# A change to a kernel

A Trainium2 kernel in raw Bass. Each change is traced through the code before it is run; then its result is given, and at the end why.

## The inputs

The reference program's inputs, by name, type and shape:

~~~text
x: float32 [512, 512]
src: int32 [16384]
dst: int32 [16384]
edge_type_4: int32 [16384]
edge_weight: float32 [16384]
L0_gnn_W: float32 [512, 512]
L0_gnn_b: float32 [512]
L0_gnn_diffusion_weights: float32 [4]
L1_gnn_W_self: float32 [512, 512]
L1_gnn_b_self: float32 [512]
L1_gnn_W_rel: float32 [4, 512, 512]
L1_gnn_b_rel: float32 [4, 512]
L1_gnn_ln1_g: float32 [512]
L1_gnn_ln1_b: float32 [512]
L1_gnn_ln2_g: float32 [512]
L1_gnn_ln2_b: float32 [512]
L1_gnn_W_ffn1: float32 [512, 1024]
L1_gnn_b_ffn1: float32 [1024]
L1_gnn_W_ffn2: float32 [1024, 512]
L1_gnn_b_ffn2: float32 [512]
L2_gnn_weight: float32 [512, 512]
L2_gnn_bias: float32 [512]
L3_gnn_Wl1: float32 [512, 512]
L3_gnn_bl1: float32 [512]
L3_gnn_Wr1: float32 [512, 512]
L3_gnn_Wl2: float32 [512, 512]
L3_gnn_bl2: float32 [512]
L3_gnn_Wr2: float32 [512, 512]
~~~

## The kernel

This version passes the check below. Parts that the changes do not touch are left out, as marked.

~~~python
from contextlib import ExitStack
import concourse.bass as bass
from concourse import mybir
F32 = mybir.dt.float32
F32R = mybir.dt.float32r
BF16 = mybir.dt.bfloat16
F16 = mybir.dt.float16
I32 = mybir.dt.int32
ALU = mybir.AluOpType
ACT = mybir.ActivationFunctionType
AX = mybir.AxisListType
PE, DVE = mybir.EngineType.PE, mybir.EngineType.DVE
P = 128
N = 512
D = 512
E = 16384
R = 4
NT = N // P
KT = D // P
# ... lines 20 to 25 left out
COLS = DB + TAIL
# ... lines 27 to 34 left out
OUT_R = R + 1
# ... lines 36 to 38 left out
HOPS = 3
HALF = N // 2
PRODUCTS = 7
STEPS = 8
SUMS = 4
GROUPS = 4
RELS = R + 1
AHEAD = 3
ADDS = 8
assert N == D and E % P == 0 and CH == P and NT * R * WIDE <= P and NT * OUT_R * COLS <= 512
def gnn_program(nc, x_in, src_in, dst_in, typ_in, wgt_in, w0_in, b0_in, dw_in, wself_in, bself_in, wrel_in, brel_in,
                g1_in, be1_in, g2_in, be2_in, wf1_in, bf1_in, wf2_in, bf2_in, w2_in, b2_in,
                wl1_in, bl1_in, wr1_in, wl2_in, bl2_in, wr2_in, out):
    with ExitStack() as keep:
        def sem(name):
            return keep.enter_context(nc.semaphore(name))
# ... lines 55 to 60 left out
        banks = keep.enter_context(nc.psum_tensor("bank", [P, 8, 512], F32))
# ... lines 62 to 71 left out
        h_t = sb("h_t", [P, KT, N], F32)
        with ExitStack() as between:
            spare = between.enter_context(nc.sbuf_tensor("spare", [P, 3 * NT * N], F32))
# ... lines 75 to 78 left out
        with ExitStack() as between:
            own_out = between.enter_context(nc.sbuf_tensor("own_out", [P, NT, D], F32))
# ... lines 81 to 84 left out
        b0 = sb("b0", [P, D], F32)
        dw = sb("dw", [P, HOPS + 1], F32)
        dw_sum = sb("dw_sum", [P, 1], F32)
        b0_loaded, dw_loaded, acc_ready = sem("b0_loaded"), sem("dw_loaded"), sem("acc_ready")
        steps_summed = sem("steps_summed")
        built, early_kept, late_kept = sem("built"), sem("early_kept"), sem("late_kept")
        proj_out, hi_ready, lo_ready, sym_ready = sem("proj_out"), sem("hi_ready"), sem("lo_ready"), sem("sym_ready")
        block = keep.enter_context(nc.Block())
        tails, block_out = build_matrices(nc, sem, sb, block, wall, x, ident, ones, eye, eps, slow_flag, load_flag, banks, psum, slots, h, h_t,
                       both_ways, bias, inv_cnt, hi[0], lo[0], cnt_b, b0, dw, dw_sum, b0_loaded, dw_loaded, acc_ready, steps_summed, built, early_kept, late_kept,
                       proj_out, hi_ready, lo_ready, sym_ready, x_in, src_in, dst_in, typ_in, wgt_in, w0_in, b0_in)
        run_blocks(nc, sem, block, wall, tails, late_kept, block_out, x, ident, ones, eye, eps, load_flag, psum, slots, h, h_t, spare, adj, cnt_r, own_out, both_ways, bias,
# ... lines 97 to 100 left out
def build_matrices(nc, sem, sb, block, wall, x, ident, ones, eye, eps, slow_flag, load_flag, banks, psum, slots, h, h_t,
# ... lines 102 to 118 left out
    if True:
# ... lines 120 to 125 left out
        iota_i, zeros = in_both(I32, N), in_both(BF16, N)
# ... lines 127 to 133 left out
        in_slots = carver(8 * KT * D, slots[:].rearrange("p a n -> p (a n)"))
# ... lines 135 to 138 left out
        in_slow = carver(8 * KT * D, slots[:].rearrange("p a n -> p (a n)"))
        slow_src, slow_key, slow_iota = in_slow(BF16, N), in_slow(BF16, 1 + V, N), in_slow(F16, R, N)
        slow_src_t, slow_key_t, slow_parts = in_slow(F32, CH), in_slow(F32, CH), in_slow(F32, V, CH)
        dst_loaded, src_loaded, typ_loaded, wgt_loaded = (sem(f"{n}_loaded") for n in ("dst", "src", "typ", "wgt"))
# ... lines 143 to 150 stand in the diff
        var_ready, std_ready, shift_ready, h_ready = sem("var0_ready"), sem("std0_ready"), sem("shift0_ready"), sem("h0_ready")
        t_ready, t_out, proj_ready = sem("h0_t_ready"), sem("h0_t_out"), sem("proj_ready")
# ... lines 153 to 170 left out
        def _(sp):
# ... lines 172 to 175 left out
            sp.dma_start(w0[:, 0:KT // 2, :], halves[0]).then_inc(w0_loaded[0], 16)
            sp.dma_start(x[:, 1, :], x_in[P:2 * P, :]).then_inc(x_loaded[1], 16)
            sp.dma_start(w0[:, KT // 2:KT, :], halves[1]).then_inc(w0_loaded[1], 16)
            for t in range(2, NT):
                sp.dma_start(x[:, t, :], x_in[t * P:(t + 1) * P, :]).then_inc(x_loaded[t], 16)
# ... lines 181 to 189 stand in the diff
                      allow_small_or_imprecise_dtypes=True).then_inc(const_ready, 1)
            pool.memset(eps[:], EPS).then_inc(const_ready, 1)
# ... lines 192 to 198 stand in the diff
                               pattern=[[-1, 2 * N - P]], channel_multiplier=1).then_inc(eye_set, 1)
        @block.scalar
        def _(act):
            act.dma_start(e_int[:, 1, :], src_in.rearrange(chunked, e=P)).then_inc(src_loaded, 16)
            act.dma_start(e_int[:, 2, :], typ_in.rearrange(chunked, e=P)).then_inc(typ_loaded, 16)
            act.wait_ge(const_ready, 2)
            act.activation(eps_root, eps[:], ACT.Sqrt)
            def empty(t):
                act.wait_ge(t_ready, t + 1)
                act.activation(h_t[:, :, t * P:(t + 1) * P], t_bank[t % 2].rearrange("p (k n) -> p k n", k=KT),
                               ACT.Copy).then_inc(t_out, 1)
            def keep_projection(m):
                act.wait_ge(proj_ready, m + 1)
                act.activation(hi0[:, m, :], proj_bank[m], ACT.Copy).then_inc(hi_ready, 1)
                act.activation(h[:, m, :], proj_bank[m], ACT.Copy).then_inc(proj_out, 1)
# ... lines 214 to 216 left out
            def normalise(t):
                act.wait_ge(shift_ready, t + 1)
                act.activation(h[:, t, :], x[:, t, :], ACT.Relu, bias=shift[:, t:t + 1], scale=rstd[:, t:t + 1])\
                    .then_inc(h_ready, 1)
            root(0)
            act.wait_ge(keys_t_ready, 1)
            act.activation(keys_t, keys_bank[:, 0:3 * P].rearrange("p (a c) -> p a c", a=3), ACT.Copy).then_inc(keys_out, 1)
# ... lines 224 to 239 left out
            def keep_block(b):
                act.wait_ge(chunk_done, closes(b) + 1)
                act.activation(wall[:, :, :, b * DB:(b + 1) * DB].rearrange("p r t d -> p t r d"),
                               block_of(b)[:, :, :, 0:DB], ACT.Copy).then_inc(block_out, 1)
                if b == NB - 1:
                    return
                act.activation(tails[:, :, :, b, :].rearrange("p r t d -> p t r d"),
                               block_of(b)[:, :, :, DB:COLS], ACT.Copy).then_inc(block_out, 1)
# ... lines 248 to 255 left out
        def _(dve):
            links = [0]
            def link(*steps):
                for ins in steps:
                    links[0] += 1
                    ins.then_inc(chain_sem, 1)
                dve.wait_ge(chain_sem, links[0])
# ... lines 263 to 272 left out
            base, bank_of, col_of = e_int[:, 0, 0:1], base_i[:, 1:2], base_i[:, 2:3]
# ... lines 274 to 286 left out
            dve.wait_ge(const_ready, 1)
# ... lines 288 to 308 left out
            dve.wait_ge(const_ready, 4)
# ... lines 310 to 369 left out
            def split_projection(m):
                dve.wait_ge(proj_out, m + 1)
                dve.tensor_tensor(lo0[:, m, :], h[:, m, :], hi0[:, m, :].bitcast(F32), ALU.subtract).then_inc(lo_ready, 1)
            at_branch = links[0]
            with dve.If_eq(slow, 0):
                types = chunks(keys_t[:, 2, :], 0, slice(0, CH // 2)).unsqueeze(2).broadcast_to([P, CH // 2, R, 2])
                kinds = pair_iota[:, 0:R, :].unsqueeze(1).broadcast_to([P, CH // 2, R, 2])
                dve.tensor_tensor(typ_hot, types, kinds, ALU.is_equal).then_inc(typ_set, 1)
                count_hot(0, WHOLE)
                moments(2)
                dve.wait_ge(typ_set, 1)
                for v in range(V):
                    by = chunks(parts[:, v, :], 0, slice(0, CH // 2)).unsqueeze(2).broadcast_to([P, CH // 2, R, 2])
                    dve.tensor_tensor(typ_wgt[:, v], typ_hot, by, ALU.mult).then_inc(typ_set, 1)
# ... lines 384 to 389 left out
                dve.wait_ge(typ_set, 1 + V)
# ... lines 391 to 397 left out
                link(add_tails(FULL_TAILS, NB // 4 * 3 - FULL_TAILS, slice(R, OUT_R)))
                keep_early_counts()
                split_projection(0)
                link(add_tails(NB // 4 * 3, 5, slice(R, OUT_R)))
                dve.tensor_copy(cnt_b[:, :, last][:, :, 0:P - 2 * DB], wall[:, R, :, N - P:N - 2 * DB]).then_inc(late_kept, 1)
                keep_last_counts()
            with dve.If_ne(slow, 0):
# ... lines 405 to 407 left out
                moments(3)
# ... lines 409 to 415 stand in the diff
                dve.wait_ge(parts_ready, 1)
                link(dve.tensor_copy(slow_parts, parts))
                dve.wait_ge(slow_t_ready, 2)
                link(dve.tensor_copy(slow_src_t, keys_bank[:, 0:P]))
                link(dve.tensor_copy(slow_key_t, keys_bank[:, P:2 * P]))
# ... lines 421 to 441 left out
                link(dve.memset(tails, 0.0))
# ... lines 443 to 445 left out
            dve.wait_ge(eye_set, 2)
        @block.tensor
        def _(pe):
# ... lines 449 to 455 stand in the diff
            for i in range(3):
# ... lines 457 to 462 left out
            pe.wait_ge(const_ready, 3)
# ... lines 464 to 466 left out
            def fill_h(t):
                pe.wait_ge(h_ready, t + 1)
                if t >= 2:
                    pe.wait_ge(t_out, t - 1)
                for k in range(KT):
                    ins = pe.transpose(t_bank[t % 2][:, k * P:(k + 1) * P], h[:, t, k * P:(k + 1) * P], ident[:])
                ins.then_inc(t_ready, 1)
# ... lines 474 to 481 left out
            for m in range(NT):
                pe.wait_ge(t_out, m + 1)
                for k in range(KT):
                    if m == 0 and k % (KT // 2) == 0:
                        pe.wait_ge(w0_loaded[k // (KT // 2)], 16)
# ... lines 487 to 502 left out
            def chunk(c, at):
                s, a, j = c // G % RING, c % G // 2, c % 2
                place = flat[:, bass.ds(at, NT * OUT_R * COLS)].rearrange("p (h r d) -> p h r d", h=NT, r=OUT_R)
# ... lines 506 to 556 left out
            def tile(t):
                return slice(t * P, (t + 1) * P)
# ... lines 559 to 562 left out
            pe.wait_ge(eye_set, 2)
# ... lines 564 to 578 left out
H_REL, H_FFN, H_SAGE1, H_SAGE2 = range(4)
FFN_TILES = [2, 0, 3, 1]
FILLS = [(what, t) for what in (H_REL, H_FFN, H_SAGE1, H_SAGE2) for t in (FFN_TILES if what == H_FFN else range(NT))]
B = 32
QB = P // B
def use_of(what, t):
    return FILLS.index((what, t))
def ffn_place(t):
    return FFN_TILES.index(t)
def run_blocks(nc, sem, block, wall, tails, late_kept, block_out, x, ident, ones, eye, eps, load_flag, psum, slots, h, h_t, spare, adj, cnt_r, own_out, both_ways, bias,
               inv_cnt, hi, lo, b0, dw, dw_sum, b0_loaded, dw_loaded, acc_ready, steps_summed, built, proj_out, hi_ready, lo_ready, sym_ready, dw_in, wself_in, bself_in, wrel_in, brel_in,
               g1_in, be1_in, g2_in, be2_in, wf1_in, bf1_in, wf2_in, bf2_in, w2_in, b2_in,
               wl1_in, bl1_in, wr1_in, wl2_in, bl2_in, wr2_in, out):
    with ExitStack() as ctx:
        def sb(name, shape, dt):
            return ctx.enter_context(nc.sbuf_tensor(name, shape, dt))
        def place(n, k=KT):
            return slots[:, n:n + k // KT, :].rearrange("p a (k n) -> p (a k) n", k=KT)
        wself, wrel = place(1), [place(2 + r) for r in range(R)]
        side = [slice(0, HALF), slice(HALF, N)]
        pair = [slice(0, 2), slice(2, NT)]
        in_spare = spare[:].rearrange("p (a k n) -> p a k n", k=2, n=HALF)
# ... lines 601 to 607 stand in the diff
        wf1 = spare[:, 0:KT * F1].rearrange("p (k n) -> p k n", k=KT)
        wf2 = place(4, GT)
        hid = place(6, GT)
        w2 = spare[:, KT * N:2 * KT * N].rearrange("p (k n) -> p k n", k=KT)
        P1, P2, P6, P7, P5, P4, P3 = range(PRODUCTS)
        SAGE_ORDER = [[P1, P2, P6, P7, P5, P4, P3], [P1, P6, P2, P7, P5, P4, P3]]
# ... lines 614 to 619 left out
        narrow = [row[:, side[i]].rearrange("p (k n) -> p k n", k=2) for row in (b0[:], both_ways[:, 0, :], both_ways[:, 1, :]) for i in range(2)]
# ... lines 621 to 648 left out
        dw_inv = sb("dw_inv", [P, HOPS, NT], F32)
# ... lines 650 to 655 left out
        rel_weight, rel_bias, rel_out = [wself] + wrel, [bself] + brel, [own_out[:]] + msg
# ... lines 657 to 665 left out
        TO_REL, MID, OUT_FFN, TO_GCN, TO_SAGE = range(5)
        NORMS = 5
# ... lines 668 to 670 left out
        h_ready = [sem(f"h_ready{n}") for n in range(NORMS)]
        t_ready, t_out = sem("t_ready"), sem("t_out")
        counts_kept, cnt_add, cnt_ready, cnt_t_ready, adj_ready = sem("counts_kept"), sem("cnt_add"), sem("cnt_ready"), sem("cnt_t_ready"), sem("adj_ready")
        inv_row_ready, deg_ready, deg_root_ready, wgt_deg_ready, wgt_deg_out = (
# ... lines 675 to 680 stand in the diff
            sem("msg_ready"), sem("msg_out"), sem("agg_ready"), sem("agg_out"))
        up_ready, up_out, up_sum, up_s_ready = sem("up_ready"), sem("up_out"), sem("up_sum"), sem("up_s_ready")
        down_ready, down_out = sem("down_ready"), sem("down_out")
        gcn_hi, last_lo, gcn_lo, near_ready, even_near_out, odd_near_out, gcn_ready, gcn_out = (
            sem("gcn_hi"), sem("last_lo"), sem("gcn_lo"), sem("near_ready"), sem("even_near_out"), sem("odd_near_out"), sem("gcn_ready"), sem("gcn_out"))
# ... lines 686 to 689 left out
        turned = [sem(f"turned{q}") for q in range(4)]
        chain_sem = sem("run_chain")
        main, t_bank, cnt_bank, misc_bank = psum[0:4], psum[4:6], psum[6], psum[7]
        hop_bank = [None, psum[4:8], psum[0:4], psum[4:8]]
        deg_bank = psum[6]
        gcn_bank = [psum[6], psum[7], psum[0], psum[1]]
# ... lines 696 to 723 left out
        def _(sp):
# ... lines 725 to 753 left out
            sp.dma_start(w2, tiled(w2_in)).then_inc(w2_loaded, 16)
# ... lines 755 to 758 left out
            sp.dma_start(out[N - P:N, side[0]], x[:, NT - 1, side[0]]).then_inc(out_stored, 16)
            sp.wait_ge(out_stored, 16 * (NT + 1))
        @block.gpsimd
        def _(pool):
# ... lines 763 to 774 left out
            def combine_messages(r):
# ... lines 776 to 779 left out
                pool.wait_ge(agg_msg_ready, SUMS * r + 1)
                pool.tensor_tensor(t2, b22, t1, ALU.subtract).then_inc(agg_msg_ready, 1)
                pool.tensor_tensor(b12, b22, b12, ALU.subtract).then_inc(agg_msg_ready, 1)
                pool.wait_ge(agg_msg_ready, SUMS * r + 2)
# ... lines 784 to 796 left out
            pool.wait_ge(acc_ready, NT)
# ... lines 798 to 801 left out
                pool.dma_start(wgt_sum[:], wall[:, r], accum_op=ALU.add).then_inc(wgt_add, 16)
# ... lines 803 to 808 stand in the diff
            pool.wait_ge(hop_ready, HOPS * NT)
# ... lines 810 to 841 left out
            def combine_own(layer):
# ... lines 843 to 845 left out
                pool.wait_ge(turned[wl], KT)
                pool.wait_ge(turned[wr], KT)
# ... lines 848 to 858 left out
            def base(layer, p):
# ... lines 860 to 877 left out
            def split_scaled(t):
                pool.wait_ge(gcn_hi, t + 1)
                pool.wait_ge(h_ready[TO_GCN], t + 1)
# ... lines 881 to 886 left out
            for t in range(NT):
                pool.wait_ge(h_ready[TO_SAGE], t + 1)
# ... lines 889 to 896 left out
        def _(act):
# ... lines 898 to 900 left out
            def root_by_degree(t):
                act.wait_ge(var_ready[TO_GCN], t + 1)
                act.activation(std[:, t:t + 1], mean_var[:, t, 1:2], ACT.Sqrt, bias=eps_deg[:, t:t + 1], scale=out_deg[:, t:t + 1])\
                    .then_inc(std_ready[TO_GCN], 1)
            def norm_relu(n, t):
                act.wait_ge(shift_ready[n], t + 1)
                act.activation(h[:, t, :], x[:, t, :], ACT.Relu, bias=shift[:, t:t + 1], scale=rstd[:, t:t + 1])\
                    .then_inc(h_ready[n], 1)
            def empty(use, to, how=ACT.Copy):
# ... lines 910 to 912 left out
            def empty_h(what, t):
                empty(use_of(what, t), h_t[:, :, t * P:(t + 1) * P], ACT.Relu if what == H_SAGE2 else ACT.Copy)
            act.wait_ge(steps_summed, 1)
            act.wait_ge(b0_loaded, 16)
            act.activation(b0[:], b0[:], ACT.Copy, scale=dw_sum[:]).then_inc(bias_weighed, 1)
            act.wait_ge(inv_row_ready, 1)
            for i in range(1, HOPS):
                for m in range(NT):
# ... lines 921 to 926 stand in the diff
                empty_h(H_REL, t)
            act.wait_ge(own_added, 16)
            act.wait_ge(built, 2)
            for t in range(NT):
                act.activation(cnt_r[:, t, :], count[t], ACT.Copy).then_inc(counts_kept, 1)
            def empty_ffn(t):
                at = ffn_place(t)
                empty(use_of(H_FFN, t), h_t[:, :, at * P:(at + 1) * P])
            def keep_up(i):
                act.wait_ge(up_ready, i + 1)
                act.activation(hid[:, NT + i, side[0]], first_bank[i][:, side[0]], ACT.Copy).then_inc(up_out, 1)
            def bend_first(i):
                act.wait_ge(up_ready, NT + i + 1)
                act.activation(hid[:, i, side[0]], first_bank[i][:, side[0]], ACT.Gelu, bias=bf1[:, i:i + 1]).then_inc(up_out, 1)
            def bend_rest(i):
                act.wait_ge(up_sum, up_sums(i, 4))
                act.activation(hid[:, i, side[1]], hid[:, i, side[1]], ACT.Gelu, bias=bf1[:, i:i + 1]).then_inc(up_out, 1)
# ... lines 944 to 964 left out
            def adjacency(t):
                act.wait_ge(cnt_t_ready, t + 1)
                act.activation(adj[:, t, :], (misc_bank if t % 2 else cnt_bank)[:], ACT.Copy).then_inc(adj_ready, 1)
# ... lines 968 to 978 left out
            def keep_near(k):
                act.wait_ge(near_ready, k + 1)
                act.activation(h_t[:, k, :], main[k][:], ACT.Copy).then_inc(even_near_out, 1)
            keep_near(0)
            keep_near(2)
            def keep_first(layer, p):
                act.wait_ge(sage_ready[layer], made(p, P1))
                act.activation(sage_rows[p][0], sage_bank[p][0][:], ACT.Copy).then_inc(first_kept, 1)
            def keep_upper(layer, p):
                act.wait_ge(sage_ready[layer], made(p, P2))
                act.activation(hi[layer][:, 2 * p, :], sage_bank[p][0][:], ACT.Copy).then_inc(out_hi, 1)
            def keep_lower(layer, p):
                act.wait_ge(lower_out, 2 * layer + p + 1)
                act.activation(hi[layer][:, 2 * p + 1, :], sage_rows[p][3], ACT.Copy).then_inc(out_hi, 1)
            root(TO_SAGE, 0)
            norm_relu(TO_SAGE, 0)
# ... lines 995 to 1002 stand in the diff
            norm_relu(TO_SAGE, 3)
            for layer in range(2):
                what = (H_SAGE1, H_SAGE2)[layer]
                if layer == 1:
                    empty_h(what, 0)
                    empty_h(what, 1)
                    keep_first(1, 0)
                empty_h(what, 2)
                keep_upper(layer, 0)
                empty_h(what, 3)
# ... lines 1013 to 1017 left out
            act.dma_start(out[N - P:N, side[1]], x[:, NT - 1, side[1]]).then_inc(out_stored, 16)
        @block.vector
        def _(dve):
            links = [0]
            def link(ins):
                links[0] += 1
                ins.then_inc(chain_sem, 1)
                dve.wait_ge(chain_sem, links[0])
# ... lines 1026 to 1045 left out
            def weigh_projection(m):
                dve.scalar_tensor_tensor(h[:, m, :], h[:, m, :], dw[:, 0:1], b0[:], ALU.mult, ALU.add).then_inc(acc_ready, 1)
# ... lines 1048 to 1051 left out
            link(dve.tensor_scalar(inv_row[:], row_sum[:], 1.0, None, ALU.max))
            dve.reciprocal(inv_row[:], inv_row[:]).then_inc(inv_row_ready, 1)
            dve.wait_ge(inv_row_ready, 1)
            for i in range(HOPS):
                link(dve.tensor_scalar(dw_inv[:, i, :], inv_row[:], dw[:, i + 1:i + 2], None, ALU.mult))
            dve.wait_ge(bias_weighed, 1)
# ... lines 1058 to 1064 stand in the diff
                for m in range(NT):
                    dve.wait_ge(hi_ready, i * NT + m + 1)
                    dve.scalar_tensor_tensor(lo[i % 2][:, m, :], hop_bank[i][m][:], inv_row[:, m:m + 1],
                                             hi[i % 2][:, m, :].bitcast(F32), ALU.mult, ALU.subtract).then_inc(lo_ready, 1)
                    if m > 0:
                        add_hop(i, m - 1)
                if i == 1:
                    add_hop(i, NT - 1)
            def rel_parts(q):
                return [bank[:].rearrange("p (k n) -> p k n", k=2) for bank in rel_bank[q]]
            def rel_sides(q):
                return [rel_bias[q][:, side[j]].unsqueeze(1).broadcast_to([P, 2, HALF]) for j in range(2)]
            def keep_right(q):
                dve.wait_ge(rel_rows_loaded, 16 * RELS)
                dve.wait_ge(msg_ready, rel_made(q, P1))
                dve.tensor_tensor(quarter(rel_out[q], 0, 1), rel_parts(q)[0], rel_sides(q)[1], ALU.add).then_inc(msg_out, 1)
# ... lines 1081 to 1096 stand in the diff
            dve.tensor_tensor(s1, a21, a22, ALU.add).then_inc(node_s_ready, 1)
            dve.wait_ge(node_s_ready, 1)
# ... lines 1099 to 1102 left out
            def weight_block(r, j, i):
                return wall[:, r, pair[i], side[j]]
            def sum_weights(r, n):
                a11, a12, a21, a22 = (weight_block(r, j, i) for j in range(2) for i in range(2))
                s1, s2, s4 = agg_s[r]
                if n == 0:
                    dve.wait_ge(wgt_add, 16 * (r + 1))
                else:
                    dve.wait_ge(agg_s_ready, SUMS * r + n)
                if n == 0:
                    ins = dve.tensor_tensor(s1, a21, a22, ALU.add)
                elif n == 1:
                    ins = dve.tensor_tensor(s2, s1, a11, ALU.subtract)
                elif n == 2:
                    ins = dve.tensor_tensor(a21, a11, a21, ALU.subtract)
# ... lines 1118 to 1136 stand in the diff
                dve.wait_ge(msg_ready, rel_made(q, P6))
                dve.wait_ge(msg_out, rel_step(q, 1))
                dve.tensor_tensor(c12, p6, c12, ALU.add).then_inc(msg_out, 1)
                sum_within(q, 1)
                dve.wait_ge(msg_ready, rel_made(q, P7))
                dve.wait_ge(msg_out, rel_step(q, 2))
                dve.tensor_tensor(c22, p74, c12, ALU.add).then_inc(msg_out, 1)
                sum_within(q, 2)
# ... lines 1145 to 1147 left out
                if q == RELS - 1:
                    dve.wait_ge(cnt_ready, 1)
# ... lines 1150 to 1155 stand in the diff
                dve.tensor_tensor(c21, c21, step, ALU.add).then_inc(msg_out, 1)
                dve.wait_ge(msg_ready, rel_made(q, P3))
                dve.tensor_tensor(c12, p53, c12, ALU.add).then_inc(msg_out, 1)
            dve.wait_ge(msg_ready, PRODUCTS * RELS)
            for n in range(SUMS):
                sum_weights(R - 1, n)
            dve.wait_ge(wgt_deg_ready, 1)
            link(dve.tensor_scalar(in_degs[:], deg_bank[:, 0:2 * NT], 1.0, None, ALU.max))
            dve.reciprocal(inv_degs[:], in_degs[:]).then_inc(wgt_deg_out, 1)
            def norm_ffn(t):
                moments(MID, t, h[:, t, :])
                affine_norm(MID, t, h[:, t, :], g1, be1, h[:, t, :]).then_inc(h_ready[MID], 1)
            def out_degrees():
                for t in range(NT):
                    ins = dve.scalar_tensor_tensor(linked[:, t, :], count[t], 0.0, eye_of(t), ALU.is_gt, ALU.add, accum_out=out_deg[:, t:t + 1])
                link(ins)
# ... lines 1172 to 1208 left out
            def turn(q, k):
                dve.wait_ge(sage_loaded[q], 16 * QB)
                raw = sage_raw[q].rearrange("p a n -> p (a n)").rearrange("p (o c t) -> p t o c", t=KT, c=B)
                dve.transpose(sage(q, k).rearrange("p (o c) -> p o c", c=B), raw[:, k]).then_inc(turned[q], 1)
            def upper_sum(i):
# ... lines 1214 to 1216 left out
                dve.tensor_tensor(first, up_bank[i % 2][0][:, side[0]], first, ALU.add).then_inc(up_sum, 1)
            def lower_sums(i):
# ... lines 1219 to 1221 left out
                dve.tensor_tensor(last, up_bank[i % 2][1][:, side[0]], first, ALU.add).then_inc(up_sum, 1)
                dve.wait_ge(up_sum, up_sums(i, 2))
                dve.tensor_tensor(last, up_bank[i % 2][2][:, side[0]], last, ALU.add).then_inc(up_sum, 1)
            def last_sums(i):
                first = hid[:, NT + i, side[0]]
                dve.wait_ge(up_ready, up_made(i, 4))
                dve.tensor_tensor(hid[:, i, side[1]], up_bank[i % 2][2][:, side[0]], first, ALU.add).then_inc(up_sum, 1)
                dve.wait_ge(up_ready, up_made(i, 5))
                dve.tensor_tensor(first, up_bank[i % 2][1][:, side[0]], first, ALU.add).then_inc(up_sum, 1)
# ... lines 1231 to 1264 left out
            for m in range(NT):
# ... lines 1266 to 1271 left out
                else:
                    for i, bank in enumerate((main[m], psum[4])):
                        dve.wait_ge(down_ready, m + i + 1)
                        dve.tensor_tensor(h[:, m, side[i]], bank[:, side[i]], h[:, m, side[i]], ALU.add).then_inc(down_out, 1)
# ... lines 1276 to 1285 left out
                link(dve.tensor_scalar(h[:, m, :], x[:, m, :], rstd[:, m:m + 1], shift[:, m:m + 1], ALU.mult, ALU.add))
# ... lines 1287 to 1289 left out
            for k in (1, 3):
                dve.wait_ge(near_ready, k + 1)
                dve.tensor_copy(h_t[:, k, :], main[k][:]).then_inc(odd_near_out, 1)
            for k in range(2, KT):
                turn(3, k)
            dve.wait_ge(inv_root_ready, 1)
            def sum_nodes(layer, p):
                a11, a12, a21, a22 = (h_t[:, pair[i], (2 * p + j) * P:(2 * p + j + 1) * P] for j in range(2) for i in range(2))
                s1, s2, s4 = sage_s[p]
                made_so_far = SUMS * (2 * layer + p)
                dve.wait_ge(t_out, use_of((H_SAGE1, H_SAGE2)[layer], 2 * p + 1) + 1)
                dve.tensor_tensor(s1, a21, a22, ALU.add).then_inc(sage_s_ready, 1)
                dve.wait_ge(sage_s_ready, made_so_far + 1)
                dve.tensor_tensor(s2, s1, a11, ALU.subtract).then_inc(sage_s_ready, 1)
                dve.tensor_tensor(a21, a11, a21, ALU.subtract).then_inc(sage_s_ready, 1)
# ... lines 1305 to 1318 stand in the diff
                dve.tensor_tensor(lo[layer][:, 2 * p, :], sage_bank[p][0][:], hi[layer][:, 2 * p, :].bitcast(F32), ALU.subtract)\
# ... lines 1320 to 1324 left out
            for layer in range(2):
                own = (h, x)[layer]
                if layer == 1:
                    sum_nodes(layer, 0)
                for p in range(2):
# ... lines 1330 to 1339 left out
                    dve.wait_ge(sage_ready[layer], made(p, P7))
# ... lines 1341 to 1365 left out
        def _(pe):
            slow = load_flag(pe, PE)
            def fill(use, blocks):
# ... lines 1369 to 1373 left out
            def fill_h(what, t, ready):
                pe.wait_ge(ready, (ffn_place(t) if what == H_FFN else t) + 1)
                spread = h[:, t, :].rearrange("p (c t) -> p t c", t=KT)
                fill(use_of(what, t), [spread[:, k] if what in (H_SAGE1, H_SAGE2) else h[:, t, k * P:(k + 1) * P] for k in range(KT)])
            def transposed(what, t):
                pe.wait_ge(t_out, use_of(what, t) + 1)
# ... lines 1380 to 1383 left out
            def tile(t):
                return slice(t * P, (t + 1) * P)
# ... lines 1386 to 1396 left out
            for i in range(1, HOPS + 1):
# ... lines 1398 to 1403 left out
                if i == HOPS:
                    pe.wait_ge(acc_ready, (i - 1) * NT)
# ... lines 1406 to 1409 left out
                for m, s in order:
# ... lines 1411 to 1414 left out
                    else:
                        pe.wait_ge(lo_ready, 1 if i == 1 else (i - 2) * NT + s + 2)
# ... lines 1417 to 1419 left out
                for m in range(2, NT):
                    for s in range(NT):
                        if (i, m, s) == (HOPS, NT - 1, 2):
                            fill_h(H_REL, 0, h_ready[TO_REL])
                        hop(m, s)
            a11, a12, a21, a22 = (quarter(h_t, j, i) for i in range(2) for j in range(2))
            s1, s2, s4 = node_s
            def half_product(bank, left, right, m, fresh):
                for k in range(2):
                    ins = pe.matmul(bank[:, m * HALF:(m + 1) * HALF], left[:, k, tile(m)], right[:, k, :],
# ... lines 1430 to 1437 left out
                    ins.then_inc(msg_ready, 1)
# ... lines 1439 to 1445 stand in the diff
            first_half(0, 0)
            first_half(1, 0)
            fill_h(H_REL, 1, h_ready[TO_REL])
# ... lines 1449 to 1453 left out
            fill_h(H_REL, 2, h_ready[TO_REL])
# ... lines 1455 to 1457 left out
            fill_h(H_REL, 3, h_ready[TO_REL])
            second(2)
            for q, n in REL_SEQ[2 * AHEAD:]:
# ... lines 1461 to 1463 left out
                if (q, n) == (RELS - 1, P1):
# ... lines 1465 to 1506 left out
            def agg_product(p, n, r):
                place = [(0, 0), (0, 1), (1, 0), (2, 1), (2, 0), (3, 0), (3, 1)][n]
# ... lines 1509 to 1519 left out
            for r in range(R):
                for n in range(PRODUCTS):
# ... lines 1522 to 1525 left out
                    if of_sums[n]:
                        pe.wait_ge(agg_s_ready, SUMS * r + of_sums[n])
                    if of_parts[n]:
                        pe.wait_ge(agg_msg_ready, SUMS * r + of_parts[n])
# ... lines 1530 to 1621 left out
            for q in range(NT):
                pe.wait_ge(adj_ready, NT + q + 1)
                if q < NT - 1:
                    pe.wait_ge(gcn_lo, q + 1)
                    for k in range(KT):
# ... lines 1627 to 1629 left out
                else:
                    pe.wait_ge(gcn_hi, NT)
                    for k in range(KT):
                        near(k, q, (hi,))
                    pe.wait_ge(last_lo, 1)
# ... lines 1635 to 1648 stand in the diff
                s1, s2, s4 = sage_s[p]
                t1, t2, t4 = sage_t[layer]
                left, right = {P1: (a11, b11), P2: (a12, b21), P6: (s2, t2), P7: (a21, b12), P5: (s1, t1), P4: (a22, t4), P3: (s4, b22)}[n]
                into = sage_bank[p][{P1: 0, P2: 0, P6: 1, P7: 2, P4: 2, P5: 3, P3: 3}[n]]
                for k in range(2):
# ... lines 1654 to 1659 stand in the diff
                for n in SAGE_ORDER[p]:
                    if (layer, p) == (0, 0) and n in (P6, P7, P5):
                        pe.wait_ge(gcn_out, 2 + (P6, P7, P5).index(n))
                    if n == P2:
                        pe.wait_ge(first_kept, so_far + 1)
                    elif n == P6:
                        pe.wait_ge(sage_s_ready, summed + 2)
                        pe.wait_ge(wide_t_ready, 2 * (SUMS * layer + 2))
                    elif n == P7:
                        pe.wait_ge(sage_s_ready, summed + 3)
                        pe.wait_ge(wide_t_ready, 2 * (SUMS * layer + 3))
                        if p == 1 and layer == 0:
                            pe.wait_ge(sage_sum, 1)
                    elif n == P4:
                        pe.wait_ge(sage_sum, 2 * so_far + 2)
                        pe.wait_ge(wide_t_ready, 2 * (SUMS * layer + 4))
                    elif n == P3:
                        pe.wait_ge(sage_s_ready, summed + 4)
# ... lines 1678 to 1686 stand in the diff
                        pe.wait_ge(out_lo, NT * layer + q + 1)
                    for part in (hi[layer], lo[layer]):
# ... lines 1689 to 1692 left out
            def means(layer, exact):
                for m in range(NT):
                    if m == 0:
                        pe.wait_ge(own_sum, 4 * layer + 2)
                    if (layer, m) == (1, NT - 1):
                        mean(layer, m, exact, main[m], side[0])
                        mean(layer, m, exact, psum[4], side[1])
                    else:
                        mean(layer, m, exact, main[m], slice(0, N))
                    if layer == 0 and m >= 2:
# ... lines 1703 to 1718 stand in the diff
                pe.wait_ge(sage_sum, 4 * layer + 4)
                pe.wait_ge(counts_kept, NT)
# ... lines 1721 to 1743 left out
~~~

## The check

Each version is built for the chip and then run in the instruction-level simulator with its race detector on. The run must end, and the outputs must be finite and agree with the reference within bounds. A version can fail by a data race, a semaphore race, a deadlock, NaN or inf, wrong values, a read of memory that it has not written, or a refusal by the build. The simulator fills memory that was never written with NaN and refuses most reads of bytes that still belong to an earlier tile. The race detector takes semaphore waits and drains, with what follows from them, as order. Queue order serves between TensorE's matmuls and transposes, except in the row-tile case below; on another engine it does not order a compute instruction's write after an earlier compute instruction's read, whatever the distance. It also counts as data races, when nothing orders them, two engines on one PSUM bank and 32-partition quadrant, reads included; two matmuls from different row tiles of one tiling mode into one bank and quadrant; and two Pool instructions in which different Q7 cores both read or both write the same 16 partitions, the cores being counted from each operand's start partition. A wait on an engine's compute instruction covers its earlier compute instructions. Most reads of SBUF or PSUM bytes last written under another tensor's name are refused, padding included.

## Change 1, to the kernel above

~~~diff
--- before.py
+++ after.py
@@ -143,8 +143,8 @@
         x_loaded = [sem(f"x{t}_loaded") for t in range(NT)]
         w0_loaded = [sem(f"w0{half}_loaded") for half in range(2)]
         const_set, ident_ready, const_ready = sem("const_set"), sem("ident_ready"), sem("const_ready")
-        zeros_set, typ_set = sem("zeros_set"), sem("typ_set")
-        eye_set, iota_ready = sem("eye_set"), sem("iota_ready")
+        typ_set = sem("typ_set")
+        eye_set = sem("eye_set")
         keys_ready, keys_t_ready, keys_out = sem("keys_ready"), sem("keys_t_ready"), sem("keys_out")
         plan_in, plan_t_ready, plan_ready = sem("plan_in"), sem("plan_t_ready"), sem("plan_ready")
         parts_ready, chain_sem = sem("parts_ready"), sem("build_chain")
@@ -181,9 +181,9 @@
             sp.dma_start(b0[:], b0_in.partition_broadcast(P)).then_inc(b0_loaded, 16)
         @block.gpsimd
         def _(pool):
-            pool.memset(zeros, 0.0).then_inc(zeros_set, 1)
+            pool.memset(zeros, 0.0).then_inc(const_set, 1)
             pool.memset(ident[:], 0.0).then_inc(const_set, 1)
-            pool.wait_ge(const_set, 1)
+            pool.wait_ge(const_set, 2)
             pool.affine_select(out=ident[:], in_=ident[:], compare_op=ALU.not_equal, fill=1.0, base=0,
                                pattern=[[-1, P]], channel_multiplier=1).then_inc(ident_ready, 1)
             pool.iota(due, pattern=[[0, 1]], base=0, channel_multiplier=PACE,
@@ -192,7 +192,7 @@
             pool.memset(ones[:], 1.0).then_inc(const_ready, 1)
             pool.iota(pair_iota, pattern=[[1, P], [0, 2]], base=0, channel_multiplier=0,
                       allow_small_or_imprecise_dtypes=True).then_inc(const_ready, 1)
-            pool.iota(iota_i, pattern=[[1, N]], base=0, channel_multiplier=0).then_inc(iota_ready, 1)
+            pool.iota(iota_i, pattern=[[1, N]], base=0, channel_multiplier=0).then_inc(const_ready, 1)
             pool.memset(eye[:], 0.0).then_inc(eye_set, 1)
             pool.wait_ge(eye_set, 1)
             pool.affine_select(out=eye[:], in_=eye[:], compare_op=ALU.not_equal, fill=1.0, base=N - P,
@@ -409,7 +409,7 @@
                 scale_and_shift(3)
                 dve.tensor_copy(e_f32[:, 0, :], src).then_inc(slow_in, 1)
                 dve.scalar_tensor_tensor(e_f32[:, 1, :], typ, float(N), dst, ALU.mult, ALU.add).then_inc(slow_in, 1)
-                dve.wait_ge(iota_ready, 1)
+                dve.wait_ge(const_ready, 5)
                 link(dve.tensor_copy(slow_iota[:, 0, :], iota_i))
                 for r in range(1, R):
                     link(dve.tensor_scalar(slow_iota[:, r, :], slow_iota[:, 0, :], float(r * N), None, ALU.add))
@@ -449,7 +449,7 @@
             def spin(n):
                 for _ in range(n):
                     pe.matmul(psum[7], zeros[:, 0:P], zeros, start=True, stop=True)
-            pe.wait_ge(zeros_set, 1)
+            pe.wait_ge(const_set, 1)
             spin(8)
             pe.wait_ge(ident_ready, 1)
             pe.wait_ge(keys_ready, 3)
@@ -601,7 +601,7 @@
         in_slot = slots[:, 0, :].rearrange("p (a k n) -> p a k n", k=2, n=HALF)
         rel_t = [[in_slot[:, i] for i in range(3)]] + [[in_spare[:, 3 * (r % 2) + i] for i in range(3)] for r in range(R)]
         node_s = [in_spare[:, 6 + i] for i in range(3)]
-        bias_step = b0[:, 0:HALF]
+        bias_step = [b0[:, 0:HALF], b0[:, HALF:N]]
         def quarter(of, rows, columns):
             return of[:, pair[rows], side[columns]]
         msg = [place(6), place(7), place(0), place(1)]
@@ -675,6 +675,7 @@
             sem("inv_row_ready"), sem("deg_ready"), sem("deg_root_ready"), sem("wgt_deg_ready"), sem("wgt_deg_out"))
         inv_root_ready = sem("inv_root_ready")
         hop_ready, bias_weighed = sem("hop_ready"), sem("bias_weighed")
+        last_scaled, last_added = sem("last_scaled"), sem("last_added")
         rel_t_ready, node_s_ready = sem("rel_t_ready"), sem("node_s_ready")
         agg_s_ready, agg_msg_ready = sem("agg_s_ready"), sem("agg_msg_ready")
         msg_ready, msg_out, agg_ready, agg_out = (
@@ -803,6 +804,9 @@
             pool.wait_ge(hop_ready, 2 * NT)
             pool.dma_start(wgt_sum[:], wall[:, 0]).then_inc(wgt_add, 16)
             pool.dma_start(cnt_sum[:], wall[:, R, 0:2, :]).then_inc(cnt_add, 16)
+            pool.wait_ge(last_scaled, 1)
+            pool.wait_ge(acc_ready, 2 * NT)
+            pool.tensor_tensor(h[:, NT - 1, :], h[:, NT - 1, :], b0[:], ALU.add).then_inc(last_added, 1)
             add_weights(1)
             pool.wait_ge(cnt_add, 16)
             pool.dma_start(cnt_sum[:], wall[:, R, 2:4, :], accum_op=ALU.add).then_inc(cnt_add, 16)
@@ -921,6 +925,8 @@
                     act.wait_ge(hop_ready, (i - 1) * NT + m + 1)
                     act.activation(hi[i % 2][:, m, :], hop_bank[i][m][:], ACT.Copy, scale=inv_row[:, m:m + 1])\
                         .then_inc(hi_ready, 1)
+            act.wait_ge(acc_ready, NT)
+            act.activation(b0[:], hop_bank[HOPS - 1][NT - 1][:], ACT.Copy, scale=dw_inv[:, HOPS - 2, NT - 1:NT]).then_inc(last_scaled, 1)
             for t in range(NT):
                 root(TO_REL, t)
                 norm_relu(TO_REL, t)
@@ -995,8 +1001,8 @@
             root(TO_SAGE, 1)
             empty_h(H_SAGE1, 0)
             norm_relu(TO_SAGE, 1)
+            empty_h(H_SAGE1, 1)
             root(TO_SAGE, 2)
-            empty_h(H_SAGE1, 1)
             norm_relu(TO_SAGE, 2)
             keep_first(0, 0)
             root(TO_SAGE, 3)
@@ -1058,7 +1064,10 @@
             for m in range(NT):
                 weigh_projection(m)
             def add_hop(i, m):
-                dve.wait_ge(acc_ready, HOPS * NT + 1 if (i, m) == (HOPS, NT - 1) else (i - 1) * NT + m + 1)
+                if (i, m) == (HOPS, NT - 1):
+                    dve.wait_ge(last_added, 1)
+                else:
+                    dve.wait_ge(acc_ready, (i - 1) * NT + m + 1)
                 dve.scalar_tensor_tensor(h[:, m, :], hop_bank[i][m][:], dw_inv[:, i - 1, m:m + 1], h[:, m, :], ALU.mult, ALU.add)\
                     .then_inc(acc_ready, 1)
             for i in range(1, HOPS):
@@ -1081,16 +1090,18 @@
             for m in range(NT):
                 dve.wait_ge(hop_ready, (HOPS - 1) * NT + m + 1)
                 add_hop(HOPS, m)
-                dve.wait_ge(acc_ready, HOPS * NT + m + (0 if m == 0 else 1))
+                dve.wait_ge(acc_ready, HOPS * NT + m)
                 link(dve.scalar_tensor_tensor(x[:, m, :], h[:, m, :], 0.0, x[:, m, :], ALU.max, ALU.add))
                 moments(TO_REL, m, x[:, m, :])
                 scale_and_shift(TO_REL, m)
-                if m == 0:
-                    add_hop(HOPS - 1, NT - 1)
                 if m == 2:
                     keep_right(0)
                     keep_right(1)
             keep_right(2)
+            def make_step(q):
+                link(dve.tensor_tensor(bias_step[q % 2], rel_bias[q][:, side[0]], rel_bias[q][:, side[1]], ALU.subtract))
+            make_step(0)
+            make_step(1)
             a11, a12, a21, a22 = (quarter(h_t, j, i) for i in range(2) for j in range(2))
             s1, s2, s4 = node_s
             dve.wait_ge(t_out, use_of(H_REL, NT - 1) + 1)
@@ -1118,19 +1129,21 @@
                 else:
                     ins = dve.tensor_tensor(s4, a12, s2, ALU.subtract)
                 ins.then_inc(agg_s_ready, 1)
-            def sum_within(q, n):
-                if q >= 3:
-                    sum_weights(q - 2, n)
-                elif q == (0 if n == 0 else 1):
-                    sum_weights(0, n)
+            FIRST_SUMS = {(0, 4): 0, (1, 2): 1, (1, 3): 2, (2, 1): 3}
+            def sum_within(q, place):
+                if q >= AHEAD and place < SUMS:
+                    sum_weights(q - 2, place)
+                elif (q, place) in FIRST_SUMS:
+                    sum_weights(0, FIRST_SUMS[q, place])
             for q in range(RELS):
                 c11, c12, c21, c22 = (quarter(rel_out[q], i, j) for i in range(2) for j in range(2))
                 p16, p6, p74, p53 = rel_parts(q)
                 left, right = rel_sides(q)
-                step = bias_step.unsqueeze(1).broadcast_to([P, 2, HALF])
+                step = bias_step[q % 2].unsqueeze(1).broadcast_to([P, 2, HALF])
                 if q > 0:
                     dve.wait_ge(msg_out, rel_step(q - 1, STEPS))
-                link(dve.tensor_tensor(bias_step, rel_bias[q][:, side[0]], rel_bias[q][:, side[1]], ALU.subtract))
+                if q >= 2:
+                    make_step(q)
                 if q >= AHEAD:
                     keep_right(q)
                 sum_within(q, 0)
@@ -1150,6 +1163,7 @@
                 sum_within(q, 3)
                 dve.wait_ge(msg_ready, rel_made(q, P2))
                 dve.tensor_tensor(c11, p16, left, ALU.add).then_inc(msg_out, 1)
+                sum_within(q, 4)
                 dve.wait_ge(msg_ready, rel_made(q, P4))
                 dve.tensor_tensor(c21, p74, c12, ALU.add).then_inc(msg_out, 1)
                 dve.wait_ge(msg_out, rel_step(q, 6))
@@ -1305,14 +1319,14 @@
                 dve.wait_ge(sage_s_ready, made_so_far + 2)
                 dve.tensor_tensor(s4, a12, s2, ALU.subtract).then_inc(sage_s_ready, 1)
             for m in range(NT):
+                if m == NT - 1:
+                    sum_nodes(0, 0)
                 dve.wait_ge(gcn_ready, m + 1)
                 dve.wait_ge(gcn_biased, m + 1)
                 dve.scalar_tensor_tensor(x[:, m, :], gcn_bank[m][:], inv_root[:, m:m + 1], x[:, m, :], ALU.mult, ALU.add)\
                     .then_inc(gcn_out, 1)
                 dve.wait_ge(gcn_out, m + 1)
                 moments(TO_SAGE, m, x[:, m, :])
-                if m == NT - 1:
-                    sum_nodes(0, 0)
                 scale_and_shift(TO_SAGE, m)
             def split_upper(layer, p):
                 dve.wait_ge(out_hi, NT * layer + 2 * p + 1)
@@ -1439,7 +1453,7 @@
             def second(q):
                 pe.wait_ge(msg_out, rel_step(q, 1))
                 block_product(rel_bank[q][0], a12, quarter(rel_weight[q], 1, 0), False)
-            pe.wait_ge(acc_ready, HOPS * NT + 1)
+            pe.wait_ge(acc_ready, HOPS * NT - 1)
             for q in range(2):
                 pe.wait_ge(wrel_loaded[q], 16)
             transposed(H_REL, 0)
@@ -1635,14 +1649,6 @@
                     for k in range(KT):
                         near(k, q, (lo,))
             pe.wait_ge(w2_loaded, 16)
-            for m in range(NT):
-                for k in range(KT):
-                    if m == 0:
-                        pe.wait_ge(odd_near_out if k % 2 else even_near_out, k // 2 + 1)
-                    if (m, k) in ((2, 2), (3, 2)):
-                        fill_h(H_SAGE1, m - 2, h_ready[TO_SAGE])
-                    ins = pe.matmul(gcn_bank[m][:], h_t[:, k, tile(m)], w2[:, k, :], start=(k == 0), stop=(k == KT - 1))
-                ins.then_inc(gcn_ready, 1)
             def sage_product(layer, p, n):
                 a11, a12, a21, a22 = (h_t[:, pair[i], tile(2 * p + j)] for j in range(2) for i in range(2))
                 b11, b12, b21, b22 = (wall[:, q, pair[i], :] for i in range(2) for q in (2 * layer, 2 * layer + 1))
@@ -1654,6 +1660,21 @@
                     ins = pe.matmul(into[:], left[:, k, :], right[:, k, :], start=(n in (P1, P6, P7, P5) and k == 0), stop=False,
                                     skip_group_check=True)
                 ins.then_inc(sage_ready[layer], 1)
+            def open_sage():
+                pe.wait_ge(turned[0], KT)
+                pe.wait_ge(gcn_out, 1)
+                transposed(H_SAGE1, 0)
+                sage_product(0, 0, P1)
+            for m in range(NT):
+                for k in range(KT):
+                    if (m, k) == (NT - 1, KT - 1):
+                        open_sage()
+                    if m == 0:
+                        pe.wait_ge(odd_near_out if k % 2 else even_near_out, k // 2 + 1)
+                    if (m, k) in ((2, 2), (3, 2)):
+                        fill_h(H_SAGE1, m - 2, h_ready[TO_SAGE])
+                    ins = pe.matmul(gcn_bank[m][:], h_t[:, k, tile(m)], w2[:, k, :], start=(k == 0), stop=(k == KT - 1))
+                ins.then_inc(gcn_ready, 1)
             def sage_products(layer, p, between):
                 so_far = 2 * layer + p
                 summed = SUMS * so_far
@@ -1678,9 +1699,10 @@
                         pe.wait_ge(own_sum, 2 * so_far + 1)
                     elif n == P5 and p == 1:
                         pe.wait_ge(out_lo, NT * layer + 1)
-                    sage_product(layer, p, n)
-                    if n in between:
-                        fill_h(*between[n])
+                    if (layer, p, n) != (0, 0, P1):
+                        sage_product(layer, p, n)
+                    for fill in between.get(n, ()):
+                        fill_h(*fill)
             def mean(layer, m, exact, into, columns):
                 for q in range(NT):
                     if m == 0:
@@ -1703,16 +1725,14 @@
                         fill_h(H_SAGE2, m - 2, sage_out[0])
             for layer in range(2):
                 what, ready = ((H_SAGE1, h_ready[TO_SAGE]), (H_SAGE2, sage_out[0]))[layer]
-                pe.wait_ge(turned[2 * layer], KT)
                 if layer == 0:
-                    pe.wait_ge(gcn_out, 1)
-                    transposed(what, 0)
-                    sage_products(0, 0, {P1: (what, 2, ready), P7: (what, 3, ready)})
+                    sage_products(0, 0, {P1: [(what, 2, ready)], P7: [(what, 3, ready)]})
                 else:
+                    pe.wait_ge(turned[2], KT)
                     transposed(what, 0)
                     pe.wait_ge(own_sum, 4)
                     pe.wait_ge(sage_out[0], 2)
-                    sage_products(1, 0, {P1: (what, 2, ready), P7: (what, 3, ready)})
+                    sage_products(1, 0, {P1: [(what, 2, ready), (what, 3, ready)]})
                     pe.wait_ge(sage_out[0], NT)
                 transposed(what, 2)
                 sage_products(layer, 1, {})
~~~

### Trace

**Step 1. Hunks in order.**
- 143: drops `zeros_set` and `iota_ready`.
- 181/192: the zeros memset increments `const_set`, and Pool waits for 2. `iota_i` becomes the fifth `const_ready` increment.
- 409/449: DVE waits `const_ready` 5. PE waits `const_set` 1.
- 601: `bias_step` becomes both halves of `b0`.
- 675: new `last_scaled` and `last_added`.
- 803: Pool adds `b0` into `h[:, 3, :]`.
- 921: ACT writes `b0` from `hop_bank[2][3]`, scaled.
- 995: `empty_h(H_SAGE1, 1)` goes before `root(TO_SAGE, 2)`.
- 1058/1081: `add_hop(3, 3)` waits `last_added`, `add_hop(2, 3)` is removed, `acc_ready` targets change, and `make_step` is new.
- 1118/1150: `sum_within` is rescheduled, with a place 4.
- 1305: `sum_nodes(0, 0)` goes before the wait for `gcn_ready` 4.
- 1439: PE waits `acc_ready` 11 instead of 13.
- 1635 to 1703: the gcn loop is moved, `open_sage` starts P1 early, and the fills become lists.

**Step 2. Merged start semaphores.** Does PE's wait for `const_set` 1 still mean that zeros is written? The zeros memset is Pool's first instruction and gives 1; the ident memset gives 2. A wait on a Pool instruction covers earlier ones under the check, and affine_select waits for 2. `const_ready` runs due 1, eps 2, ones 3, pair_iota 4, iota_i 5. Waits for 1 to 4 keep their meaning, and `dve.wait_ge(const_ready, 5)` covers `iota_i`.

**Step 3. The count of `acc_ready`.** `weigh_projection` gives 1 to 4. `add_hop(1, 0..3)` gives 5 to 8, and `add_hop(2, 0..2)` gives 9, 10 and 11. Formerly `add_hop(3, 0)` gave 12 and `add_hop(2, 3)` gave 13, so later waits had an extra 1. Now `add_hop(3, m)` gives 12 + m, that is 12, 13, 14 and 15. The new wait is `HOPS * NT + m`, that is 12, 13, 14 and 15: exact on every trip. PE's `(i - 1) * NT` is 8 at i = 3, which is reached.

**Step 4. Values of the moved hop.** The removed step added `hop_bank[2][3] * dw_inv[:, 1, 3]` to `h[:, 3, :]`. ACT now forms that with `scale=dw_inv[:, HOPS - 2, NT - 1:NT]`, the same slice, and Pool adds it. `dw_inv` was written by linked DVE instructions before `weigh_projection`, so `acc_ready` 4 covers it. `b0` is read last by the fourth `weigh_projection`, also covered by 4. Pool waits for `last_scaled` 1 and `acc_ready` 8, so `add_hop(1, 3)` has written `h[:, 3]`. Pool's operands are in SBUF, which is legal. `add_hop(3, 3)` waits `last_added` 1. The sum is complete.

**Step 5. The new ACT read of PSUM.** `hop_bank[2] = psum[0:4]`, so `hop_bank[HOPS - 1][NT - 1]` is `psum[3]`, all 128 partitions. Who else touches bank 3 at that time? ACT's trip (i, m) = (2, 3) waits `hop_ready` 8, copies bank 3 into `hi[0][:, 3, :]` and raises `hi_ready` to 12 (4 projections, 4 of hop 1, 4 of hop 2). DVE's trip (2, 3) waits `hi_ready` `i * NT + m + 1` = 12, then runs `scalar_tensor_tensor(lo[i % 2][:, m, :], hop_bank[i][m][:], ...)`, which reads bank 3 in all four quadrants.

ACT's next instructions are `act.wait_ge(acc_ready, NT)` and the new activation on `hop_bank[HOPS - 1][NT - 1]`. Four is met by `weigh_projection(3)`, before any hop split, so that wait holds nothing back. Once `hi_ready` is 12, both engines are free to read bank 3.

Could another edge order them? From DVE's split to ACT there would have to be a wait that covers the split, such as one for `acc_ready` 11 (`add_hop(2, 2)`, issued after the split) or a `lo_ready` wait on ACT. Lines 921 to 926 are wholly in the diff and have only `hop_ready` and `acc_ready` 4. The `hop_ready` 8 that ACT has seen precedes the DVE split, as it precedes the `hi` copy that the split awaits. From ACT to DVE, the split asks only for `hi_ready` 12, raised by the instruction before the new one. A wait covers earlier instructions, not the later activation. No edge exists either way.

"PSUM — Partial Sum Buffer" says that a ScalarE read with a VectorE read on one bank and quadrant collides, the same bytes included. The check counts reads too. This is a bank conflict.

**Step 6. PE's wait for 11.** Does PE overwrite bank 3 under the ACT read? After that wait comes `transposed(H_REL, 0)`, which needs `t_out` from ACT's `empty_h(H_REL, 0)`, later on ACT than the new activation. This write is ordered.

**Step 7. Use of `b0` afterwards.** `make_step(0)` and `make_step(1)` come after DVE has waited `last_added` 1, so Pool has finished reading `b0`. They follow `keep_right`, which waits for the bias rows. `make_step(2)` writes half 0 after the wait for `rel_step(1, STEPS)`, past q = 0's last use. The same distance holds for q = 3 and 4.

**Step 8. Weight sums.** Relation 0 gets n = 0 at (0, 4), 1 at (1, 2), 2 at (1, 3) and 3 at (2, 1), in order. For q = 3 and 4, places 0 to 3 serve relations 1 and 2; place 4 is barred by `place < SUMS`. Pool now delays `add_weights(1)` until `last_scaled` and `acc_ready` 8, neither of which needs those sums. No cycle appears.

**Step 9. Early SAGE.** At (m, k) = (3, 3), `open_sage` waits for `gcn_out` 1 and for the emptying of fill 0, issued at (2, 2). Fill 1 is issued at (3, 2), before it. ACT empties fill 1 before `root(TO_SAGE, 2)`, and `norm_relu(1)` precedes that. DVE's `sum_nodes(0, 0)` waits for fill 1 only, which does not need `gcn_ready` 4, so there is no deadlock. Its in-place a21 write is to tile 0, blocks 2 and 3, while P1 reads blocks 0 and 1 and gcn m = 3 reads tile 3. The bank of `sage_bank[0][0]` and the placing of the turns of matrix 0 are in lines left out. P1 is skipped in `sage_products`, so it runs once. For layer 1, the two fills after P1 keep their order and readiness waits; the bank wait inside `fill` is not printed.

**Step 10. Forecast.** The arithmetic and the later waits hold together in the printed lines. The first fault met is in Step 5: ACT's scaled read of `psum[3]` and DVE's `lo` split of the same bank have no ordering edge on any schedule. The detector should report a data race of the PSUM bank kind.

Verdict before the run: it fails with a data race (chance of passing: 6 in 100).

### Result

The version failed with a data race.

~~~text
PsumBankConflict: PSUM bank conflict (core 0): DVE READ(bank) and the earlier Activation READ(bank) both use PSUM bank 3, partitions 0-31, and nothing orders them: the earlier instruction is Activation instruction #97 and engine DVE is only synchronized with Activation instructions through #96.
Prior Instruction I-2233 : ACT Activation wait:S[acc_ready]>=4 out=[dt.float32@b0_set:[[512, 128], [1, 512]]] in=[dt.float32@bank_set+1536:[[4096, 128], [1, 512]], 0, dt.float32@dw_inv_set+7:[[12, 128], [1, 1]], 0] func=ActivationFunctionType.Copy  update:S[last_scaled]++1
Current Instruction I-2469 : DVE TensorScalarPtr wait:S[hi_ready]>=12 out=[dt.float32r@lo0_set+1536:[[2048, 128], [1, 512]]] in=[dt.float32@bank_set+1536:[[4096, 128], [1, 512]], dt.float32@columns_set+19:[[36, 128], [1, 1]], dt.float32@hi0_set+1536:[[2048, 128], [1, 512]]] op0=AluOpType.mult reverse0=False op1=AluOpType.subtract reverse1=False apply_transpose=False is_tensor_scalar_addr=False is_scalar_tensor_tensor=True is_tensor_tensor_scan=False negate_second_output=False  update:S[lo_ready]++1
~~~

## Trying a fix

Step 5 found it: Activation #97 is the scaled copy into `b0`, the DVE instruction is the `lo` split under `hi_ready` 12, both on bank 3. The repair orders the copy after that split: `acc_ready` 11, raised by `add_hop(2, 2)`, issued behind it.

~~~diff
--- before.py
+++ after.py
@@ -926,5 +926,5 @@
                     act.activation(hi[i % 2][:, m, :], hop_bank[i][m][:], ACT.Copy, scale=inv_row[:, m:m + 1])\
                         .then_inc(hi_ready, 1)
-            act.wait_ge(acc_ready, NT)
+            act.wait_ge(acc_ready, HOPS * NT - 1)
             act.activation(b0[:], hop_bank[HOPS - 1][NT - 1][:], ACT.Copy, scale=dw_inv[:, HOPS - 2, NT - 1:NT]).then_inc(last_scaled, 1)
             for t in range(NT):
~~~

The eleventh increment comes from a DVE instruction behind the split, so waiting for it covers the split's read of bank 3, and also the earlier needs at 4. Neither `add_hop(2, 2)` nor that split waits for the new ACT copy, so no cycle arises. The risk lies in faults hidden so far: the longer use of both halves of `b0`, which `narrow` shares, and the early P1, whose bank stands in left-out lines. Passing is likely. Chance of passing: 82 in 100.

The patched version passed the check.

The run confirms that the wait for `acc_ready` 11 removes the conflict and that no second fault shows in this check; the patched version was not run on a chip. The patch cures the fault. It also waits for `add_hop(2, 2)`, one DVE instruction more than the split, and gives up the overlap with that add. No part of the change is lost, though no hunk was tested alone.

## Why change 1 failed

The deciding rule is printed in the check and on the Trainium skill's page "PSUM — Partial Sum Buffer": two engines on one bank and quadrant conflict when nothing orders them, reads included. Before the change, `add_hop(HOPS - 1, NT - 1)` ran on the engine that makes the split, and ACT's copy into `hi` was ordered before both.

A chip can be harmed: the page measured ScalarE and VectorE reads overlapping there as `PSUM_COLLISION`, mostly with wrong data.

The trace in hindsight. The forecast was right, and Step 5 decided it.

Step 9 is false at "Its in-place a21 write is to tile 0, blocks 2 and 3". The order `for j in range(2) for i in range(2)` makes a21 `pair[0]` at tile 2p + 1, so for p = 0 it is tile 1, blocks 0 and 1. P1 reads a11, tile 0, blocks 0 and 1, so the two stay disjoint.

Step 9 left `sage_bank[0][0]`, the turns of matrix 0 and the bank wait inside `fill` to left-out lines. The patched version keeps the early P1 and passes, which settles those doubts for the check.

To carry over. When a PSUM read moves from VectorE to ScalarE, look for waits or drains, or what follows from them, that order it against every access of that bank and quadrant by another engine, reads included. A VectorE wait met by ScalarE's preceding copy does not cover the read issued after that copy.
